# A change to a kernel

A Trainium2 kernel in Tile for eight cores. Each change is traced through the code before it is run; then its result is given, and at the end why.

## The inputs

From the reference program:

~~~python
kernel_name = 'mk_recurrent_d2_jaxref_r8_bce96d'
~~~

The reference program's inputs, by name, type and shape, before any split over the cores:

~~~text
L0_attn_x: bfloat16 [16, 256, 128]
L0_attn_w_qkv: bfloat16 [128, 384]
L0_attn_b_qkv: bfloat16 [384]
L0_attn_w_out: bfloat16 [128, 128]
L0_attn_b_out: bfloat16 [128]
L0_attn_w1_rpe: bfloat16 [1, 32]
L0_attn_b1_rpe: bfloat16 [32]
L0_attn_w2_rpe: bfloat16 [32, 16]
L0_attn_b2_rpe: bfloat16 [16]
L0_ffn_router_weight: bfloat16 [8, 128]
L0_ffn_router_bias: bfloat16 [8]
L0_ffn_gate_up_proj: bfloat16 [8, 128, 512]
L0_ffn_gate_up_bias: bfloat16 [8, 512]
L0_ffn_down_proj: bfloat16 [8, 256, 128]
L0_ffn_down_bias: bfloat16 [8, 128]
L1_attn_qk_w: bfloat16 [128, 256]
L1_attn_qk_b: bfloat16 [256]
L1_attn_v_w: bfloat16 [128, 128]
L1_attn_cproj_w: bfloat16 [128, 128]
L1_attn_resid_gain: bfloat16 [1, 16, 1, 1]
L1_attn_skip_gain: bfloat16 [1, 16, 1, 1]
L1_attn_centre_gain: bfloat16 [1, 16, 1, 1]
L1_ffn_W: bfloat16 [128, 128]
L1_ffn_b: bfloat16 [128]
L1_ffn_V_r: bfloat16 [128, 32]
L1_ffn_C: bfloat16 [128, 32]
~~~

## The kernel

This version passes the check below.

~~~python
import math
import numpy as np
import ml_dtypes
import concourse.bass as bass
from concourse import mybir
A = mybir.ActivationFunctionType
ALU = mybir.AluOpType
AX = mybir.AxisListType
BF = mybir.dt.bfloat16
F32 = mybir.dt.float32
F16 = mybir.dt.float16
F32R = mybir.dt.float32r
PSUM = bass.MemoryType.PSUM
NEG = -3.0e38
RT8 = math.sqrt(8.0)
SB2SB = True
NWARM = 11
def input_shard_spec():
    return {"L0_attn_x": (("core_a", "core_b", "hbm"), None, None)}
def _consts():
    d = 255.0 - np.arange(512, dtype=np.float64)
    rel = np.sign(d) * np.log1p(np.abs(d))
    relc = np.broadcast_to(rel.astype(np.float32), (32, 512)).copy()
    ident = np.eye(128, dtype=np.float32)
    i = np.arange(128)
    u = np.arange(224) - 96
    m_qk = np.where(u[None, :] > (i % 32)[:, None], NEG, 0.0).astype(np.float32)
    m_kq = np.where(u[None, :] < (i % 32)[:, None], NEG, 0.0).astype(np.float32)
    cb = np.concatenate([ident, m_qk, m_kq], axis=1).astype(ml_dtypes.bfloat16)
    k = np.arange(256)
    ut = np.where(k[:, None] <= k[None, :], -1.0 / (k[None, :] + 1.0), 0.0)
    ut = ut.reshape(2, 128, 256).transpose(1, 0, 2).reshape(128, 512).astype(np.float16)
    ones_pad = np.zeros((128, 160), np.float16)
    for g in range(4):
        ones_pad[:, 40 * g:40 * g + 8] = 1.0
    ch = np.concatenate([ut, ones_pad], axis=1)
    rep = (i % 32) // 8
    msk = np.stack([np.where(rep == 1, -1.0, 0.0), np.where(rep == 2, -1.0, 0.0)], axis=1)
    iota8 = np.broadcast_to(np.arange(8, dtype=np.float32), (128, 8))
    eps = np.full((128, 1), 1e-5)
    gm = (((i % 32) // 8)[:, None] == np.arange(4)[None, :]).astype(np.float64)
    cf = np.concatenate([ident, msk, iota8, eps, gm], axis=1).astype(np.float32)
    return relc, cb, ch, cf
def kernel(tc, ins, outs):
    nc = tc.nc
    out = outs[0]
    relc_n, cb_n, ch_n, cf_n = _consts()
    relc_d = nc.inline_tensor(relc_n, name="c_rel")
    cb_d = nc.inline_tensor(cb_n, name="c_bf")
    ch_d = nc.inline_tensor(ch_n, name="c_h")
    cf_d = nc.inline_tensor(cf_n, name="c_f")
    from contextlib import ExitStack
    ctx = ExitStack()
    W = ctx.enter_context(tc.tile_pool(name="wts", bufs=1))
    wk = ctx.enter_context(tc.tile_pool(name="work", bufs=3))
    dr = ctx.enter_context(tc.tile_pool(name="dram", bufs=1, space=bass.MemoryType.DRAM))
    pB = ctx.enter_context(tc.tile_pool(name="pB", bufs=8, space=PSUM))
    def T(shape, dt, name):
        return W.tile(shape, dt, name=name)
    def bank():
        return pB.tile([128, 512], F32, name="B")
    mm = nc.tensor.matmul
    tr = nc.tensor.transpose
    V = nc.vector
    S = nc.scalar
    G = nc.gpsimd
    ld = nc.sync.dma_start
    x = T([128, 2, 2, 128], BF, "x")
    rp = T([33, 18], BF, "rp")
    relc = T([32, 512], F32, "relc")
    cf = T([128, 143], F32, "cf")
    idf = cf[:, 0:128]
    nmq, nmk = cf[:, 128:129], cf[:, 129:130]
    iota8 = cf[:, 130:138]
    eps = cf[:, 138:139]
    gm = cf[:, 139:143]
    wqkv = T([128, 384], BF, "wqkv")
    rows = T([128, 1024], BF, "rows")
    cb = T([128, 576], BF, "cb")
    idb = cb[:, 0:128]
    m_qk, m_kq = cb[:, 128:352], cb[:, 352:576]
    rw = T([8, 128], BF, "rw")
    gub = T([8, 512], BF, "gub")
    dnb = T([8, 128], BF, "dnb")
    gup = T([128, 8, 512], BF, "gup")
    dwn = T([128, 8, 2, 128], BF, "dwn")
    wo = T([128, 128], BF, "wo")
    qkw = T([128, 256], BF, "qkw")
    vw = T([128, 128], BF, "vw")
    cw = T([128, 128], BF, "cw")
    fw = T([128, 128], BF, "fw")
    vc = T([128, 64], BF, "vc")
    gains = T([128, 3, 16], BF, "gains")
    qkb = T([128, 2], BF, "qkb")
    qkbf = T([128, 6], F32, "qkbf")
    idh = T([128, 128], F16, "idh")
    ch = T([128, 672], F16, "ch")
    onesp = ch[:, 512:672]
    V.memset(rows[:].bitcast(F32), 0.0)
    def row(lo, n, nm):
        ld(out=rows[0:1, lo:lo + n], in_=ins[nm].rearrange("(o j) -> o j", o=1))
    ld(out=x[:], in_=ins["L0_attn_x"].rearrange("b (p c) d -> p b c d", c=2))
    ld(out=rp[0:32, 0:1], in_=ins["L0_attn_w1_rpe"].rearrange("o j -> j o"))
    ld(out=rp[0:32, 1:2], in_=ins["L0_attn_b1_rpe"].rearrange("(j o) -> j o", o=1))
    ld(out=rp[0:32, 2:18], in_=ins["L0_attn_w2_rpe"][:, :])
    ld(out=rp[32:33, 2:18], in_=ins["L0_attn_b2_rpe"].rearrange("(o j) -> o j", o=1))
    nc.scalar.dma_start(out=relc[:], in_=relc_d[:, :])
    nc.scalar.dma_start(out=cf[:], in_=cf_d[:, :])
    nc.scalar.dma_start(out=wqkv[:], in_=ins["L0_attn_w_qkv"][:, :])
    row(0, 384, "L0_attn_b_qkv")
    ld(out=cb[:], in_=cb_d[:, :])
    ld(out=rw[:], in_=ins["L0_ffn_router_weight"][:, :])
    row(896, 8, "L0_ffn_router_bias")
    ld(out=gub[:], in_=ins["L0_ffn_gate_up_bias"][:, :])
    gsrc = ins["L0_ffn_gate_up_proj"].rearrange("e d n -> d e n")
    ld(out=gup[:, 0:2], in_=gsrc[:, 0:2])
    ld(out=gup[:, 2:8], in_=gsrc[:, 2:8])
    ld(out=dnb[:], in_=ins["L0_ffn_down_bias"][:, :])
    def late_loads():
        ld(out=dwn[:], in_=ins["L0_ffn_down_proj"].rearrange("e (p c) h -> p e c h", c=2))
        ld(out=ch[:], in_=ch_d[:, :])
        ld(out=wo[:], in_=ins["L0_attn_w_out"][:, :])
        row(384, 128, "L0_attn_b_out")
        row(512, 128, "L1_ffn_b")
        ld(out=qkb[:], in_=ins["L1_attn_qk_b"].rearrange("(c p) -> p c", p=128))
        ld(out=qkw[:], in_=ins["L1_attn_qk_w"][:, :])
        ld(out=vw[:], in_=ins["L1_attn_v_w"][:, :])
        ld(out=cw[:], in_=ins["L1_attn_cproj_w"][:, :])
        ld(out=fw[:], in_=ins["L1_ffn_W"][:, :])
        ld(out=vc[:, 0:32], in_=ins["L1_ffn_V_r"][:, :])
        ld(out=vc[:, 32:64], in_=ins["L1_ffn_C"][:, :])
        for gi, nm in enumerate(["resid", "skip", "centre"]):
            ld(out=gains[:, gi],
               in_=ins["L1_attn_%s_gain" % nm].rearrange("o h a b -> o (h a b)").broadcast_to([128, 16]))
    ones = T([128, 512], BF, "ones")
    G.memset(ones[:].bitcast(F32), float(np.array([0x3f803f80], np.uint32).view(np.float32)[0]))
    zeros = T([128, 128], BF, "zeros")
    G.memset(zeros[:], 0.0)
    def heat(banks, n):
        for bk in banks:
            mm(bk[:, 0:n], zeros[:], ones[:, 0:n], start=False, stop=False, skip_group_check=True)
    def preheat(bk, n):
        for _ in range(n):
            mm(bk[:, 256:512], zeros[:], ones[:, 0:256], start=True, stop=True, skip_group_check=True)
    negones = T([128, 128], BF, "negones")
    G.memset(negones[:], -1.0)
    hr = T([33, 512], F32, "hr")
    G.memset(hr[32:33, :], 1.0)
    wq_a = T([128, 4, 4, 4, 8], BF, "wqa")
    wk_a = T([128, 4, 4, 4, 8], BF, "wka")
    bq_a = T([128, 4, 4, 4, 8], BF, "bqa")
    bk_a = T([128, 4, 4, 4, 8], BF, "bka")
    for t in (wq_a, wk_a):
        V.memset(t[:].rearrange("d g r k i -> d (g r k i)").bitcast(F32), 0.0)
    for t in (bq_a, bk_a):
        G.memset(t[:].rearrange("d g r k i -> d (g r k i)").bitcast(F32), 0.0)
    mpad = T([128, 2, 4, 2, 4, 32], BF, "mpad")
    mpad1 = T([128, 2, 4, 2, 4, 32], BF, "mpad1")
    Vp = T([128, 2, 2, 4, 160], F16, "Vp")
    Vp1 = T([128, 2, 2, 4, 160], F16, "Vp1")
    phase_a = ctx.enter_context(ExitStack())
    phase_a.enter_context(tc.manual_schedule(engines={mybir.EngineType.Activation}))
    S.preload_act_table_set("natural_log_exp_and_others")
    wps = bank()
    for _ in range(NWARM):
        mm(wps[:], ones[:, 0:128], ones[:], start=True, stop=True)
    def ln_stats(b, src, st, mv):
        for c in range(2):
            V.bn_stats(st[:, b, c], src[:, b, c])
            V.bn_aggr(mv[:, b, c], st[:, b, c])
    st0 = T([128, 2, 2, 6], F32, "st0")
    mv0 = T([128, 2, 2, 2], F32, "mv0")
    rs0 = T([128, 2, 2], F32, "rs0")
    xn = T([128, 2, 2, 128], F32, "xn")
    xh = T([128, 2, 256], F16, "xh")
    xl = T([128, 2, 256], F16, "xl")
    for b in range(2):
        ln_stats(b, x, st0, mv0)
    rpf = T([33, 18], F32, "rpf")
    V.tensor_copy(rpf[0:32, 0:2], rp[0:32, 0:2])
    V.tensor_scalar(rpf[:, 2:18], rp[:, 2:18], RT8, None, ALU.mult)
    S.activation(hr[0:32, :], relc[:], A.Relu, bias=rpf[0:32, 1:2], scale=rpf[0:32, 0:1])
    gps = bank()
    mm(gps[0:16, :], rpf[:, 2:18], hr[:], start=True, stop=True)
    S.activation(rs0[:], mv0[:, :, :, 1], A.Ln, bias=eps)
    S.activation(rs0[:], rs0[:], A.Exp, scale=-0.5)
    ghl = T([16, 2, 512], BF, "ghl")
    S.activation(ghl[:, 0], gps[0:16, :], A.Copy)
    V.tensor_tensor(ghl[:, 1], gps[0:16, :], ghl[:, 0], ALU.subtract)
    hank = []
    if SB2SB:
        for g in range(4):
            w = T([128, 992], BF, "hank%d" % g)
            s = ghl[g:g + 1]
            ps_ = s.ap[0][0]
            src = bass.AP(s.tensor, s.offset, [[4 * ps_, 4], [1, 32], [1, 992]])
            ld(out=w[:], in_=src)
            hank.append(w)
    else:
        gd = dr.tile([16, 2, 512], BF, name="gd")
        ld(out=gd[:], in_=ghl[:])
        for g in range(4):
            w = T([128, 992], BF, "hank%d" % g)
            base = gd[g]
            src = bass.AP(base.tensor, base.offset, [[4096, 4], [1, 32], [1, 992]])
            ld(out=w[:], in_=src)
            hank.append(w)
    late_loads()
    for b in range(2):
        tp = bank()
        for c in range(2):
            V.tensor_scalar(xn[:, b, c], x[:, b, c], mv0[:, b, c, 0:1], rs0[:, b, c:c + 1], ALU.subtract, ALU.mult)
            tr(tp[:, c * 128:(c + 1) * 128], xn[:, b, c], idf)
        src_v = tp[:, 0:256].rearrange("d (c p) -> d c p", c=2)
        hv = xh[:, b].rearrange("d (p c) -> d c p", c=2)
        S.activation(hv, src_v, A.Copy)
        V.tensor_tensor(xl[:, b].rearrange("d (p c) -> d c p", c=2), src_v, hv, ALU.subtract)
    xh2 = xh[:].rearrange("d b t -> d (b t)")
    xl2 = xl[:].rearrange("d b t -> d (b t)")
    for rep in range(3):
        V.tensor_copy(wq_a[:, :, :, rep, :], wqkv[:, 0:128].rearrange("d (r g i) -> d g r i", r=4, g=4))
        V.tensor_copy(wk_a[:, :, :, rep, :], wqkv[:, 128:256].rearrange("d (r g i) -> d g r i", r=4, g=4))
        G.tensor_copy(bq_a[0:1, :, :, rep, :], rows[0:1, 0:128].rearrange("d (r g i) -> d g r i", r=4, g=4))
        G.tensor_copy(bk_a[0:1, :, :, rep, :], rows[0:1, 128:256].rearrange("d (r g i) -> d g r i", r=4, g=4))
    G.memset(bk_a[0:1, :, :, 3, 0:1], -1.0)
    zero32 = lambda t: G.memset(t, 0.0)
    zero32(mpad[:].rearrange("p b g t r i -> p (b g t r i)").bitcast(F32))
    zero32(Vp[:].rearrange("p b k r i -> p (b k r i)").bitcast(F32))
    zero32(mpad1[:].rearrange("p b g t r i -> p (b g t r i)").bitcast(F32))
    zero32(Vp1[:].rearrange("p b k r i -> p (b k r i)").bitcast(F32))
    dnb2 = T([8, 128], F16, "dnb2")
    rwT = T([128, 8], BF, "rwT")
    gb = T([128, 2, 2, 8], F32, "gb")
    lg = T([128, 4, 8], F32, "lg")
    t8 = T([128, 4, 8], F32, "t8")
    ix = T([128, 4, 8], mybir.dt.uint32, "ix")
    ixf = T([128, 4, 8], F32, "ixf")
    ex = T([128, 4, 8], F32, "ex")
    sm = T([128, 4], F32, "sm")
    mk = T([128, 4, 8], F32, "mk")
    cwt = T([128, 4, 8], F32, "cwt")
    cwT = T([8, 512], F16, "cwT")
    cwb = T([128, 8, 512], F16, "cwb")
    cwd = dr.tile([8, 512], F16, name="cwd")
    def router_logits():
        tps = bank()[:].bitcast(BF)
        tr(tps[:, 0:8], rw[:], idb[0:8, 0:8])
        for k, off in enumerate([0, 256]):
            for c in range(2):
                tr(tps[:, 8 + 16 * k + 8 * c:16 + 16 * k + 8 * c], gub[:, off + c:off + 256:2], idb[0:8, 0:8])
        V.tensor_copy(rwT[:], tps[:, 0:8])
        V.tensor_scalar(gb[:, 0], tps[:, 8:24].rearrange("p (c e) -> p c e", c=2), 1.702, None, ALU.mult)
        V.tensor_scalar(gb[:, 1], tps[:, 24:40].rearrange("p (c e) -> p c e", c=2), 1.0, None, ALU.add)
        lps = bank()
        for b in range(2):
            for c in range(2):
                o = lps[:, 16 * b + 8 * c:16 * b + 8 * c + 8]
                mm(o, xh[:, b, c:256:2], rwT[:], start=True, stop=False)
                mm(o, xl[:, b, c:256:2], rwT[:], start=False, stop=False)
                mm(o, ones[:, 0:128], rows[:, 896:904], start=False, stop=True)
        V.tensor_copy(lg[:], lps[:, 0:32].rearrange("p (t e) -> p t e", t=4))
        for t in range(4):
            V.max(t8[:, t], lg[:, t])
        V.tensor_tensor(ex[:], lg[:], t8[:, :, 0:1].broadcast_to([128, 4, 8]), ALU.subtract)
        S.activation(ex[:], ex[:], A.Exp)
        for t in range(4):
            V.max_index(ix[:, t], t8[:, t], lg[:, t])
        V.tensor_copy(ixf[:], ix[:])
        for t in range(4):
            V.tensor_scalar(mk[:, t], iota8, ixf[:, t, 0:1], None, ALU.is_equal)
            V.scalar_tensor_tensor(mk[:, t], iota8, ixf[:, t, 1:2], mk[:, t], ALU.is_equal, ALU.add)
        V.tensor_reduce(out=sm[:], in_=ex[:], axis=AX.X, op=ALU.add)
        V.reciprocal(sm[:], sm[:])
        V.tensor_tensor(cwt[:], ex[:], mk[:], ALU.mult)
        V.tensor_tensor(cwt[:], cwt[:], sm[:].unsqueeze(2).broadcast_to([128, 4, 8]), ALU.mult)
    def router_bc():
        ps = bank()
        for t in range(4):
            tr(ps[0:8, 128 * t:128 * t + 128], cwt[:, t], idf)
        cv = cwT[:].rearrange("e (b p c) -> e b c p", b=2, c=2)
        V.tensor_scalar(cv, ps[0:8, :].rearrange("e (b c p) -> e b c p", b=2, c=2), 1.0 / 1.702, None, ALU.mult)
        V.tensor_scalar(dnb2[:], dnb[:], 1.702, None, ALU.mult)
        ld(out=cwd[:], in_=cwT[:])
        ld(out=cwb[:], in_=bass.AP(cwd[:].tensor, cwd[:].offset, [[0, 128], [512, 8], [1, 512]]))
    Qa = [T([128, 2, 256], F32R, "qa%d" % g) for g in range(4)]
    Ka = [T([128, 2, 256], F32R, "ka%d" % g) for g in range(4)]
    def proj(g):
        for which in range(2):
            wa, ba = (wq_a, bq_a) if which == 0 else (wk_a, bk_a)
            ps = bank()
            lw = wa[:, g].rearrange("d r k i -> d (r k i)")
            lb = ba[:, g].rearrange("d r k i -> d (r k i)")
            rev = slice(None, None, -1) if which == 0 else slice(None)
            mm(ps[:], lw, xh[:, :, rev], start=True, stop=False)
            mm(ps[:], lw, xl[:, :, rev], start=False, stop=False)
            mm(ps[:], lb, ones[:], start=False, stop=True)
            hi = wk.tile([128, 512], F32R, name="qkhi", bufs=2)
            S.activation(hi[:], ps[:], A.Copy)
            dst = (Qa if which == 0 else Ka)[g]
            V.scalar_tensor_tensor(dst[:].rearrange("p b t -> p (b t)"), hi[:].bitcast(F32), nmq if which == 0 else nmk, ps[:], ALU.mult, ALU.add)
    def vproj():
        for b in range(2):
            ps = bank()
            for kt in range(2):
                o = ps[:, 128 * kt:128 * kt + 128]
                mm(o, xh[:, b, 128 * kt:128 * kt + 128], wqkv[:, 256:384], start=True, stop=False)
                mm(o, ones[:, 0:128], rows[:, 256:384], start=False, stop=True)
            for kt in range(2):
                V.tensor_copy(
                    Vp[:, b, kt].rearrange("p r (g i) -> p r g i", g=4)[:, :, :, 0:8],
                    ps[:, 128 * kt:128 * kt + 128].rearrange("p (r g i) -> p r g i", r=4, g=4))
    def id32(r):
        return idb[32 * r:32 * r + 32, 32 * r:32 * r + 32]
    ALL = ((0, 1, 2, 3),)
    HALF = ALL
    def bias_mm(banks, g, rs):
        for a in range(2):
            for j in range(4):
                for r in rs:
                    w = hank[g][32 * r:32 * r + 32, 512 * a + 32 * j:512 * a + 32 * j + 384]
                    src = bass.AP(w.tensor, w.offset, [list(w.ap[0]), [128, 2], [1, 256]])
                    mm(banks[r][32 * j:32 * j + 32, :].rearrange("p (k t) -> p k t", k=2), id32(r), src,
                       start=False, stop=(a == 1), skip_group_check=True)
    def mask_mm(banks, mt):
        for j in range(4):
            for r in range(4):
                ps = banks[r][32 * j:32 * j + 32, 0:384]
                dst = bass.AP(ps.tensor, ps.offset, [list(ps.ap[0]), [256, 2], [1, 128]])
                src = mt[32 * r:32 * r + 32, 96 - 32 * j:224 - 32 * j].unsqueeze(1).broadcast_to([32, 2, 128])
                mm(dst, id32(r), src, start=False, stop=True, skip_group_check=True)
    bk = {}
    def p1_l0(b, g, parts=HALF):
        banks = [bank() for _ in range(4)]
        q, k = Qa[g], Ka[g]
        for rs in parts:
            for qt in range(2):
                for r in rs:
                    p0 = 32 * r
                    mm(banks[r][:, 256 * qt:256 * qt + 256], q[p0:p0 + 32, b, 128 * qt:128 * qt + 128], k[p0:p0 + 32, b, :],
                       start=(qt == 0), stop=False, skip_group_check=True)
            bias_mm(banks, g, rs)
            if b == 0 and g == 3:
                heat([banks[r] for r in rs], 512)
        bk[b, g] = banks
    def rd_l0(b, g):
        banks = bk[b, g]
        for r in range(4):
            V.tensor_reduce(out=mpad[:, b, g, :, r, 24], in_=banks[r][:].rearrange("p (t k) -> p t k", t=2), axis=AX.X, op=ALU.max)
    def pass1_l0(b, g):
        p1_l0(b, g, ALL)
        rd_l0(b, g)
    mts = {}
    def m_rows(key, mp, b, g2):
        ps = bank()[:].bitcast(BF)
        for i in range(2):
            for qt in range(2):
                tr(ps[:, 256 * i + 128 * qt:256 * i + 128 * qt + 128], mp[:, b, g2 + i, qt].rearrange("p r i -> p (r i)"), idb)
        for i in range(2):
            V.tensor_tensor(Qa[g2 + i][:, b], Qa[g2 + i][:, b].bitcast(F32), ps[:, 256 * i:256 * i + 256], ALU.add)
    pts = {}
    def qk2_l0(b, g, hot=0):
        banks = [bank() for _ in range(4)]
        q, k = Qa[g], Ka[g]
        for rs in HALF:
            for kt in range(2):
                for r in rs:
                    p0 = 32 * r
                    mm(banks[r][:, 256 * kt:256 * kt + 256], k[p0:p0 + 32, b, 128 * kt:128 * kt + 128], q[p0:p0 + 32, b, :],
                       start=(kt == 0), stop=False, skip_group_check=True)
                    if hot and kt == 0 and r < 3:
                        heat([banks[r]] * (1, 1, 3)[r], 256)
            bias_mm(banks, g, rs)
        bk["q", b, g] = banks
    def ep(key, lo=0, hi=4):
        for r in range(lo, hi):
            pt = wk.tile([128, 512], F16, name="pt", bufs=24)
            S.activation(pt[:], bk[key][r][:], A.Exp, scale=1.0 / RT8)
            pts.setdefault(key, []).append(pt)
    def pv_l0(b, g, O):
        tiles = pts["q", b, g]
        for kt in range(2):
            for r in range(4):
                st = (g == 0 and kt == 0)
                rhs = tiles[r][:, 256 * kt:256 * kt + 256]
                mm(O[32 * r:32 * r + 32, 0:256], Vp[:, b, kt, r, 32 * g:32 * g + 32], rhs, start=st,
                   stop=(g == 3 and kt == 1), skip_group_check=True)
            for r in range(4):
                rhs = tiles[r][:, 256 * kt:256 * kt + 256]
                mm(O[32 * r:32 * r + 32, 256:512], onesp[:, 32 * g:32 * g + 32], rhs, start=False,
                   stop=(g == 3 and kt == 1), skip_group_check=True)
    OT = T([128, 2, 256], F16, "OT")
    def recip(O):
        rc = wk.tile([128, 256], F32, name="rc", bufs=2)
        S.activation(rc[:], O[:, 256:512], A.Ln)
        S.activation(rc[:], rc[:], A.Exp, scale=-1.0)
        return rc
    def rcp(O):
        return recip(O)
    def ot0(b, O, rc):
        V.tensor_tensor(OT[:, b, ::-1], O[:, 0:256], rc[:], ALU.mult)
    act = T([128, 8, 2, 512], F16, "act")
    gg = T([128, 2, 2, 128], F32, "gg")
    z7 = 7.0 * 1.702
    glu7 = z7 / (1.0 + math.exp(-z7))
    gls, ubs = {}, {}
    def moe_up(e):
        gl = wk.tile([128, 2, 512], F16, name="gl", bufs=6)
        ub = wk.tile([128, 2, 512], F16, name="ub", bufs=6)
        for c in range(2):
            ps = bank()
            mm(ps[:], gup[:, e, c:256:2], xh2, start=True, stop=True)
            S.activation(gl[:, c], ps[:], A.Silu, bias=gb[:, 0, c, e:e + 1], scale=1.702)
        for c in range(2):
            ps = bank()
            mm(ps[:], gup[:, e, 256 + c:512:2], xh2, start=True, stop=True)
            S.activation(ub[:, c], ps[:], A.Identity, bias=gb[:, 1, c, e:e + 1])
        gls[e], ubs[e] = gl, ub
    def moe_weight(e):
        gl, ub = gls[e], ubs[e]
        V.tensor_scalar(gl[:], gl[:], glu7, None, ALU.min)
        V.tensor_scalar(ub[:], ub[:], -6.0, 8.0, ALU.max, ALU.min)
        (G if e in (1, 3) else V).tensor_tensor(gl[:], gl[:], cwb[:, e].unsqueeze(1).broadcast_to([128, 2, 512]), ALU.mult)
        (G if e < 7 else V).tensor_tensor(act[:, e], ub[:], gl[:], ALU.mult)
    def sig_exp(sg):
        S.activation(sg, sg, A.Exp, scale=-1.0)
        S.activation(sg, sg, A.Ln, bias=1.0)
        S.activation(sg, sg, A.Exp, scale=-1.0)
    sg0 = [T([128, 256], F32, "sg0_%d" % b) for b in range(2)]
    Y = {}
    def moe_down(b, h):
        if h == 0:
            Y[b] = bank()
        ps = Y[b]
        if h == 0:
            for c in range(2):
                o = ps[:, 128 * c:128 * c + 128]
                mm(o, cwT[:, 256 * b + c:256 * b + 256:2], dnb2[:], start=(c == 0), stop=False, skip_group_check=True)
        for e in range(4 * h, 4 * h + 4):
            for c in range(2):
                o = ps[:, 128 * c:128 * c + 128]
                for ci in range(2):
                    mm(o, act[:, e, ci, 256 * b + c:256 * b + 256:2], dwn[:, e, ci], start=False,
                       stop=(e == 7 and ci == 1), skip_group_check=True)
    def moe_y(b):
        V.tensor_copy(gg[:, b].rearrange("p c d -> p (c d)"), Y[b][:, 0:256])
        V.tensor_scalar(sg0[b][:], gg[:, b].rearrange("p c d -> p (c d)"), -44.0, None, ALU.max)
    def gate_mul(b):
        f = gg[:, b].rearrange("p c d -> p (c d)")
        V.tensor_tensor(f, f, sg0[b][:], ALU.mult)
    x1 = T([128, 2, 2, 128], F32, "x1")
    def resid_pe(b, n=0):
        ps = bank()
        preheat(ps, n)
        for c in range(2):
            o = ps[:, 128 * c:128 * c + 128]
            mm(o, OT[:, b, c:256:2], wo[:], start=True, stop=False)
            mm(o, ones[:, 0:128], rows[:, 384:512], start=False, stop=True)
        return ps
    def resid_v(b, ps):
        t = wk.tile([128, 2, 128], F32, name="r0")
        V.tensor_tensor(t[:], gg[:, b], ps[:, 0:256].rearrange("p (c d) -> p c d", c=2), ALU.mult)
        V.tensor_tensor(x1[:, b], t[:], x[:, b], ALU.add)
        ln_stats(b, x1, st1, mv1)
    vct = T([32, 256], BF, "vct")
    vsk = T([128, 2, 128], F16, "vsk")
    weff = T([128, 128], BF, "weff")
    def l1_weights():
        V.tensor_copy(qkbf[:, 0:2], qkb[:])
        V.tensor_scalar(qkbf[:, 2:6], gm, qkbf[:, 1:2], None, ALU.mult)
        G.tensor_copy(idh[:], idf)
        vct_ps = bank()[:].bitcast(BF)
        tr(vct_ps[0:32, 0:128], vc[:, 0:32], idb)
        tr(vct_ps[0:32, 128:256], vc[:, 32:64], idb)
        V.tensor_copy(vct[:], vct_ps[0:32, 0:256])
        we_ps = bank()
        mm(we_ps[:, 0:128], fw[:], idb, start=True, stop=False)
        mm(we_ps[:, 0:128], vct[:, 0:128], vct[:, 128:256], start=False, stop=True)
        for i in range(2):
            G.tensor_tensor(vsk[:, i].rearrange("p (h i) -> p h i", i=8), vw[:].rearrange("p (h i) -> p h i", i=8),
                            gains[:, 1 + i].unsqueeze(2).broadcast_to([128, 16, 8]), ALU.mult)
        V.tensor_copy(weff[:], we_ps[:, 0:128])
    zh = T([128, 2, 256], F16, "zh")
    QK1 = [T([128, 5, 256], F32R, "qk1_%d" % b) for b in range(2)]
    Vs1 = T([128, 2, 2, 128], F16, "Vs1")
    g1 = T([128, 2, 2, 128], F32, "g1")
    st1 = T([128, 2, 2, 6], F32, "st1")
    mv1 = T([128, 2, 2, 2], F32, "mv1")
    rs1 = T([128, 2, 2], F32, "rs1")
    zn = T([128, 2, 2, 128], F16, "zn")
    def rs_a(b):
        S.activation(rs1[:, b], mv1[:, b, :, 1], A.Ln, bias=eps)
        S.activation(rs1[:, b], rs1[:, b], A.Exp, scale=-0.5)
    def zn_v(b):
        for c in range(2):
            V.tensor_scalar(zn[:, b, c], x1[:, b, c], mv1[:, b, c, 0:1], rs1[:, b, c:c + 1], ALU.subtract, ALU.mult)
    def zt_pe(b, n=0):
        tp = bank()
        preheat(tp, n)
        tp = tp[:].bitcast(F16)
        for c in range(2):
            tr(tp[:, c * 128:(c + 1) * 128], zn[:, b, c], idh[:])
        return tp
    def zh_v(b, tp):
        V.tensor_copy(zh[:, b].rearrange("d (p c) -> d c p", c=2), tp[:, 0:256].rearrange("d (c p) -> d c p", c=2))
    def qk1_pe(b, two=False, n=0):
        ps = bank()
        if two:
            pa = bank()
            for _ in range(n):
                mm(pa[:, 0:256], zeros[:], ones[:, 0:256], start=True, stop=True, skip_group_check=True)
        mm(ps[:, 0:256], qkw[:, 0:128], zh[:, b], start=True, stop=True)
        mm(ps[:, 256:512], qkw[:, 128:256], zh[:, b], start=True, stop=True)
        if not two:
            return ps
        mm(pa[:, 256:512], qkw[:, 128:256], zh[:, b], start=True, stop=True)
        return ps, pa
    def qk1_v(b, ps, i):
        if i == 0:
            V.tensor_scalar(QK1[b][:, 0], ps[:, 0:256], qkbf[:, 0:1], None, ALU.add)
        else:
            V.tensor_scalar(QK1[b][:, i], ps[:, 256:512], qkbf[:, 1:2], gm[:, i - 1:i], ALU.add, ALU.mult)
    def qk1_a(b, ps, i):
        if i == 0:
            S.activation(QK1[b][:, 0], ps[:, 0:256], A.Identity, bias=qkbf[:, 0:1])
        else:
            S.activation(QK1[b][:, i], ps[:, 256:512], A.Identity, bias=qkbf[:, 1 + i:2 + i], scale=gm[:, i - 1:i])
    def v_pe(b):
        ps = bank()
        for kt in range(2):
            zk = zh[:, b, 128 * kt:128 * kt + 128]
            mm(ps[:, 128 * kt:128 * kt + 128], zk, vw[:], start=True, stop=True)
            mm(ps[:, 256 + 128 * kt:384 + 128 * kt], zk, vsk[:, 1], start=True, stop=True)
        return ps
    def v_v(b, ps):
        for kt in range(2):
            V.tensor_tensor(
                Vp1[:, b, kt].rearrange("p r (g i) -> p r g i", g=4)[:, :, :, 0:8],
                ps[:, 128 * kt:128 * kt + 128].rearrange("p (r g i) -> p r g i", r=4, g=4),
                gains[:, 0].rearrange("p (r g) -> p r g", r=4).unsqueeze(3).broadcast_to([128, 4, 4, 8]), ALU.mult)
        S.activation(Vs1[:, b].rearrange("p k d -> p (k d)"), ps[:, 256:512], A.Copy)
    sk = T([128, 2, 256], F16, "sk")
    def skip_pe(b):
        ps = bank()
        mm(ps[:, 0:256], Vs1[:, b, 0], ch[:, 0:256], start=True, stop=False)
        mm(ps[:, 0:256], Vs1[:, b, 1], ch[:, 256:512], start=False, stop=False)
        mm(ps[:, 0:256], vsk[:, 0], zh[:, b], start=False, stop=True)
        return ps
    def skip_a(b, ps):
        S.activation(sk[:, b], ps[:, 0:256], A.Copy)
    sg1 = T([128, 512], F32, "sg1")
    g1f = g1[:].rearrange("p b c d -> p (b c d)")
    def gate_pe():
        ps = bank()
        for b in range(2):
            for c in range(2):
                o = ps[:, 256 * b + 128 * c:256 * b + 128 * c + 128]
                mm(o, zh[:, b, c:256:2], weff[:], start=True, stop=False)
                mm(o, ones[:, 0:128], rows[:, 512:640], start=False, stop=True)
        return ps
    def gate_v(ps):
        S.activation(g1f, ps[:], A.Copy)
    def gate_max():
        V.tensor_scalar(sg1[:], g1f, -44.0, None, ALU.max)
    def diag(bk, j, u):
        v = bk[32 * j:32 * j + 32, :]
        if u == 0:
            return v.rearrange("p (n t) -> p n t", t=128)
        return v.rearrange("p (n k t) -> p n k t", k=2, t=128)[:, :, 1]
    def mask_l1(banks, mt, u, rs):
        for j in range(4):
            for r in rs:
                src = mt[32 * r:32 * r + 32, 96 - 32 * j:224 - 32 * j].unsqueeze(1).broadcast_to([32, 4 if u == 0 else 2, 128])
                mm(diag(banks[r], j, u), id32(r), src, start=False, stop=True, skip_group_check=True)
    def p1_l1(b, u):
        banks = [bank() for _ in range(4)]
        q, k = QK1[b][:, 0], QK1[b]
        for rs in HALF:
            for r in rs:
                p0 = 32 * r
                if u == 0:
                    mm(banks[r][:].rearrange("p (g t) -> p g t", g=4), q[p0:p0 + 32, 0:128], k[p0:p0 + 32, 1:5, 0:128],
                       start=True, stop=False, skip_group_check=True)
                else:
                    mm(banks[r][:].rearrange("p (g t) -> p g t", g=2), q[p0:p0 + 32, 128:256], k[p0:p0 + 32, 2 * u - 1:2 * u + 1, :],
                       start=True, stop=False, skip_group_check=True)
            mask_l1(banks, m_qk, u, rs)
        bk[1, b, u] = banks
    def rd_l1(b, u, lo=0, hi=4):
        banks = bk[1, b, u]
        for r in range(lo, hi):
            if u == 0:
                V.tensor_reduce(out=mpad1[:, b, :, 0, r, 0], in_=banks[r][:].rearrange("p (g t) -> p g t", g=4), axis=AX.X, op=ALU.max)
            else:
                V.tensor_reduce(out=mpad1[:, b, 2 * u - 2:2 * u, 1, r, 0], in_=banks[r][:].rearrange("p (g t) -> p g t", g=2),
                                axis=AX.X, op=ALU.max)
    def mr1(b, u, n=0):
        ps = bank()
        preheat(ps, n)
        ps = ps[:].bitcast(BF)
        gs = range(4) if u == 0 else range(2 * u - 2, 2 * u)
        for i, g in enumerate(gs):
            tr(ps[:, 128 * i:128 * i + 128], mpad1[:, b, g, min(u, 1)].rearrange("p r i -> p (r i)"), idb)
        return ps
    def mr1_v(b, u, ps):
        n = 4 if u == 0 else 2
        mt = wk.tile([128, n, 128], BF, name="mt%d" % n, bufs=n // 2 if n == 4 else 3)
        V.tensor_copy(mt[:].rearrange("p g q -> p (g q)"), ps[:, 0:128 * n])
        mts[1, b, u] = mt
    def mr1_a(b, u, ps):
        n = 4 if u == 0 else 2
        mt = wk.tile([128, n, 128], BF, name="mt%d" % n, bufs=n // 2 if n == 4 else 3)
        S.activation(mt[:].rearrange("p g q -> p (g q)"), ps[:, 0:128 * n], A.Copy)
        mts[1, b, u] = mt
    def qf1(b, u, hot=0):
        mt = mts[1, b, u]
        banks = [bank() for _ in range(4)]
        q, k = QK1[b][:, 0], QK1[b]
        for rs in HALF:
            for n in range(4):
                for r in rs:
                    p0 = 32 * r
                    g, kt = (n, 0) if u == 0 else (2 * u - 2 + n // 2, n % 2)
                    qs = slice(0, 128) if u == 0 else slice(128, 256)
                    mm(banks[r][:, 128 * n:128 * n + 128], k[p0:p0 + 32, 1 + g, 128 * kt:128 * kt + 128], q[p0:p0 + 32, qs],
                       start=(n == 0), stop=False, skip_group_check=True)
            heat([banks[rs[1]]] * hot, 512)
            for r in rs:
                p0 = 32 * r
                if u == 0:
                    mm(banks[r][:].rearrange("p (g t) -> p g t", g=4), negones[p0:p0 + 32, :], mt[p0:p0 + 32], start=False,
                       stop=False, skip_group_check=True)
                else:
                    mm(banks[r][:].rearrange("p (g k t) -> p g k t", g=2, k=2), negones[p0:p0 + 32, :],
                       mt[p0:p0 + 32].unsqueeze(2).broadcast_to([32, 2, 2, 128]), start=False, stop=False,
                       skip_group_check=True)
            mask_l1(banks, m_kq, u, rs)
        bk["q1", b, u] = banks
    def pv_l1(b, u, O):
        tiles = pts["q1", b, u]
        q0 = 0 if u == 0 else 128
        for n in range(4):
            g, kt = (n, 0) if u == 0 else (2 * u - 2 + n // 2, n % 2)
            for r in range(4):
                rhs = tiles[r][:, 128 * n:128 * n + 128]
                mm(O[32 * r:32 * r + 32, q0:q0 + 128], Vp1[:, b, kt, r, 32 * g:32 * g + 32], rhs, start=(u == 0 and n == 0),
                   stop=False, skip_group_check=True)
            for r in range(4):
                rhs = tiles[r][:, 128 * n:128 * n + 128]
                mm(O[32 * r:32 * r + 32, 256 + q0:384 + q0], onesp[:, 32 * g:32 * g + 32], rhs, start=False,
                   stop=(u == 2 and n == 3), skip_group_check=True)
    x2 = T([128, 2, 256], BF, "x2")
    every = [T([128, 8, 256], BF, "every%d" % b) for b in range(2)]
    def o1_v(b, O, rc):
        o1 = wk.tile([128, 256], F16, name="o1", bufs=2)
        V.tensor_tensor(o1[:], O[:, 0:256], rc[:], ALU.mult)
        return o1
    def out0(b):
        ps = bank()
        for c in range(2):
            mm(ps[:, 128 * c:128 * c + 128], sk[:, b, c:256:2], cw[:], start=(c == 0), stop=False, skip_group_check=True)
        return ps
    def out1(b, ps, o1):
        for c in range(2):
            mm(ps[:, 128 * c:128 * c + 128], o1[:, c:256:2], cw[:], start=False, stop=(c == 1), skip_group_check=True)
    def fin_v(b, ps):
        t = wk.tile([128, 256], F32, name="fin", bufs=2)
        V.tensor_tensor(t[:], ps[:, 0:256], g1[:, b].rearrange("p c d -> p (c d)"), ALU.mult)
        V.tensor_tensor(x2[:, b], t[:], x1[:, b].rearrange("p c d -> p (c d)"), ALU.add)
    def gather(b):
        with tc.collective(replica_groups=[list(range(8))], shared_outs=[every[b][:]], sems=1) as cc:
            (recv,) = cc.sems
            cc.remote_dma_broadcast_einops(every[b][:], x2[:, b], remote_sem=recv, repeat="R p f -> S p R f")
            cc.wait_inc(recv, 16, acquire=[every[b][:]])
        ld(out=out[b:16:2].rearrange("r (p c) d -> p r (c d)", c=2), in_=every[b][:])
    proj(0)
    router_logits()
    S.preload_act_table_set("silu_and_others")
    pass1_l0(0, 0)
    proj(1)
    moe_up(0)
    router_bc()
    moe_up(1)
    pass1_l0(0, 1)
    proj(2)
    moe_up(2)
    moe_weight(0)
    moe_up(3)
    pass1_l0(0, 2)
    proj(3)
    moe_up(4)
    moe_weight(1)
    moe_weight(2)
    moe_up(5)
    pass1_l0(0, 3)
    m_rows(0, mpad, 0, 0)
    moe_weight(3)
    moe_weight(4)
    moe_up(6)
    vproj()
    m_rows(0, mpad, 0, 2)
    moe_up(7)
    pre = S.preload_act_table_set("natural_log_exp_and_others")
    phase_a.close()
    ctx.enter_context(tc.issue_after(pre.ins))
    l1_weights()
    ET = mybir.EngineType
    ctx.enter_context(tc.manual_schedule(engines={ET.PE, ET.DVE, ET.Activation}))
    Q0 = lambda b, g: ("q", b, g)
    Q1 = lambda b, u: ("q1", b, u)
    qk2_l0(0, 0)
    p1_l0(1, 0)
    ep(Q0(0, 0))
    rd_l0(1, 0)
    qk2_l0(0, 1, 2)
    moe_weight(5)
    ep(Q0(0, 1))
    p1_l0(1, 1)
    rd_l0(1, 1)
    moe_weight(6)
    qk2_l0(0, 2)
    ep(Q0(0, 2))
    p1_l0(1, 2)
    rd_l0(1, 2)
    qk2_l0(0, 3)
    m_rows(0, mpad, 1, 0)
    moe_weight(7)
    ep(Q0(0, 3))
    p1_l0(1, 3)
    rd_l0(1, 3)
    qk2_l0(1, 0)
    ep(Q0(1, 0))
    O0 = bank()
    pv_l0(0, 0, O0)
    pv_l0(0, 1, O0)
    moe_down(0, 0)
    m_rows(0, mpad, 1, 2)
    qk2_l0(1, 1)
    moe_down(0, 1)
    moe_y(0)
    pv_l0(0, 2, O0)
    pv_l0(0, 3, O0)
    ep(Q0(1, 1))
    sig_exp(sg0[0][:])
    rc = rcp(O0)
    gate_mul(0)
    ot0(0, O0, rc)
    qk2_l0(1, 2)
    rps = resid_pe(0)
    O1 = bank()
    pv_l0(1, 0, O1)
    resid_v(0, rps)
    ep(Q0(1, 2))
    qk2_l0(1, 3)
    moe_down(1, 0)
    rs_a(0)
    zn_v(0)
    tp = zt_pe(0)
    zh_v(0, tp)
    pv_l0(1, 1, O1)
    kps, kpa = qk1_pe(0, True)
    ep(Q0(1, 3))
    qk1_v(0, kps, 0)
    qk1_v(0, kps, 1)
    qk1_v(0, kps, 2)
    qk1_a(0, kpa, 3)
    qk1_a(0, kpa, 4)
    moe_down(1, 1)
    moe_y(1)
    pv_l0(1, 2, O1)
    p1_l1(0, 0)
    pv_l0(1, 3, O1)
    sig_exp(sg0[1][:])
    rc = rcp(O1)
    rd_l1(0, 0, 0, 2)
    gate_mul(1)
    ot0(1, O1, rc)
    p1_l1(0, 1)
    rps = resid_pe(1)
    rd_l1(0, 0, 2, 3)
    resid_v(1, rps)
    rd_l1(0, 0, 3, 4)
    rs_a(1)
    mt = mr1(0, 0, 13)
    mr1_a(0, 0, mt)
    zn_v(1)
    tp = zt_pe(1, 2)
    zh_v(1, tp)
    rd_l1(0, 1, 0, 1)
    kps, kpa = qk1_pe(1, True, 6)
    qk1_v(1, kps, 0)
    qk1_v(1, kps, 1)
    qk1_a(1, kpa, 2)
    qk1_a(1, kpa, 3)
    qk1_a(1, kpa, 4)
    rd_l1(0, 1, 1, 4)
    qf1(0, 0, 3)
    ep(Q1(0, 0))
    p1_l1(0, 2)
    mt = mr1(0, 1, 6)
    mr1_a(0, 1, mt)
    qf1(0, 1, 3)
    rd_l1(0, 2)
    ep(Q1(0, 1))
    p1_l1(1, 0)
    mt = mr1(0, 2)
    rd_l1(1, 0, 0, 1)
    mr1_v(0, 2, mt)
    rd_l1(1, 0, 1, 4)
    qf1(0, 2, 3)
    ep(Q1(0, 2))
    p1_l1(1, 1)
    mt = mr1(1, 0)
    gps1 = gate_pe()
    gate_v(gps1)
    rd_l1(1, 1, 0, 1)
    mr1_v(1, 0, mt)
    rd_l1(1, 1, 1, 3)
    gate_max()
    rd_l1(1, 1, 3, 4)
    qf1(1, 0, 3)
    ep(Q1(1, 0))
    p1_l1(1, 2)
    mt = mr1(1, 1)
    vps0 = v_pe(0)
    rd_l1(1, 2, 0, 1)
    mr1_v(1, 1, mt)
    rd_l1(1, 2, 1, 4)
    qf1(1, 1, 3)
    sig_exp(sg1[:])
    ep(Q1(1, 1))
    vps1 = v_pe(1)
    mt = mr1(1, 2)
    mr1_v(1, 2, mt)
    v_v(0, vps0)
    v_v(1, vps1)
    qf1(1, 2, 1)
    O0 = bank()
    pv_l1(0, 0, O0)
    pv_l1(0, 1, O0)
    pv_l1(0, 2, O0)
    ep(Q1(1, 2), 0, 3)
    V.tensor_tensor(g1f, g1f, sg1[:], ALU.mult)
    sps = skip_pe(0)
    V.tensor_copy(sk[:, 0], sps[:, 0:256])
    sps = skip_pe(1)
    V.tensor_copy(sk[:, 1], sps[:, 0:256])
    rc = rcp(O0)
    ep(Q1(1, 2), 3, 4)
    o1 = o1_v(0, O0, rc)
    O1 = bank()
    pv_l1(1, 0, O1)
    pv_l1(1, 1, O1)
    ops = out0(0)
    out1(0, ops, o1)
    fin_v(0, ops)
    gather(0)
    ops = out0(1)
    pv_l1(1, 2, O1)
    rc = rcp(O1)
    o1 = o1_v(1, O1, rc)
    out1(1, ops, o1)
    fin_v(1, ops)
    gather(1)
    ctx.close()
~~~

## The check

Each version is built for the chip and then run in the instruction-level simulator with its race detector on. The run must end, and the outputs must be finite and agree with the reference within bounds. A version can fail by a data race, a semaphore race, a deadlock, NaN or inf, wrong values, a read of memory that it has not written, or a refusal by the build. The simulator fills memory that was never written with NaN and refuses most reads of bytes that still belong to an earlier tile. Tile gives a tile its slot at its first write; tiles of one tag take their slots in the order in which the code first writes them, while other ready work may be reordered; a deadlock over slots is found when the kernel is built.

## Change 1, to the kernel above

~~~diff
--- before.py
+++ after.py
@@ -11,7 +11,7 @@
 F16 = mybir.dt.float16
 F32R = mybir.dt.float32r
 PSUM = bass.MemoryType.PSUM
-NEG = -3.0e38
+BIG = 3.0e38
 RT8 = math.sqrt(8.0)
 SB2SB = True
 NWARM = 11
@@ -24,9 +24,8 @@
     ident = np.eye(128, dtype=np.float32)
     i = np.arange(128)
     u = np.arange(224) - 96
-    m_qk = np.where(u[None, :] > (i % 32)[:, None], NEG, 0.0).astype(np.float32)
-    m_kq = np.where(u[None, :] < (i % 32)[:, None], NEG, 0.0).astype(np.float32)
-    cb = np.concatenate([ident, m_qk, m_kq], axis=1).astype(ml_dtypes.bfloat16)
+    m_qk = np.where(u[None, :] > (i % 32)[:, None], BIG, 0.0).astype(np.float32)
+    cb = np.concatenate([ident, m_qk], axis=1).astype(ml_dtypes.bfloat16)
     k = np.arange(256)
     ut = np.where(k[:, None] <= k[None, :], -1.0 / (k[None, :] + 1.0), 0.0)
     ut = ut.reshape(2, 128, 256).transpose(1, 0, 2).reshape(128, 512).astype(np.float16)
@@ -38,7 +37,7 @@
     msk = np.stack([np.where(rep == 1, -1.0, 0.0), np.where(rep == 2, -1.0, 0.0)], axis=1)
     iota8 = np.broadcast_to(np.arange(8, dtype=np.float32), (128, 8))
     eps = np.full((128, 1), 1e-5)
-    gm = (((i % 32) // 8)[:, None] == np.arange(4)[None, :]).astype(np.float64)
+    gm = (((i % 32) // 8)[:, None] == np.arange(4)[None, :]).astype(np.float64) / -RT8
     cf = np.concatenate([ident, msk, iota8, eps, gm], axis=1).astype(np.float32)
     return relc, cb, ch, cf
 def kernel(tc, ins, outs):
@@ -76,9 +75,9 @@
     gm = cf[:, 139:143]
     wqkv = T([128, 384], BF, "wqkv")
     rows = T([128, 1024], BF, "rows")
-    cb = T([128, 576], BF, "cb")
+    cb = T([128, 352], BF, "cb")
     idb = cb[:, 0:128]
-    m_qk, m_kq = cb[:, 128:352], cb[:, 352:576]
+    m_qk = cb[:, 128:352]
     rw = T([8, 128], BF, "rw")
     gub = T([8, 512], BF, "gub")
     dnb = T([8, 128], BF, "dnb")
@@ -142,8 +141,6 @@
     def preheat(bk, n):
         for _ in range(n):
             mm(bk[:, 256:512], zeros[:], ones[:, 0:256], start=True, stop=True, skip_group_check=True)
-    negones = T([128, 128], BF, "negones")
-    G.memset(negones[:], -1.0)
     hr = T([33, 512], F32, "hr")
     G.memset(hr[32:33, :], 1.0)
     wq_a = T([128, 4, 4, 4, 8], BF, "wqa")
@@ -155,7 +152,7 @@
     for t in (bq_a, bk_a):
         G.memset(t[:].rearrange("d g r k i -> d (g r k i)").bitcast(F32), 0.0)
     mpad = T([128, 2, 4, 2, 4, 32], BF, "mpad")
-    mpad1 = T([128, 2, 4, 2, 4, 32], BF, "mpad1")
+    nm1 = T([128, 2, 3, 4, 4], F32, "nm1")
     Vp = T([128, 2, 2, 4, 160], F16, "Vp")
     Vp1 = T([128, 2, 2, 4, 160], F16, "Vp1")
     phase_a = ctx.enter_context(ExitStack())
@@ -226,7 +223,6 @@
     zero32 = lambda t: G.memset(t, 0.0)
     zero32(mpad[:].rearrange("p b g t r i -> p (b g t r i)").bitcast(F32))
     zero32(Vp[:].rearrange("p b k r i -> p (b k r i)").bitcast(F32))
-    zero32(mpad1[:].rearrange("p b g t r i -> p (b g t r i)").bitcast(F32))
     zero32(Vp1[:].rearrange("p b k r i -> p (b k r i)").bitcast(F32))
     dnb2 = T([8, 128], F16, "dnb2")
     rwT = T([128, 8], BF, "rwT")
@@ -587,54 +583,35 @@
         bk[1, b, u] = banks
     def rd_l1(b, u, lo=0, hi=4):
         banks = bk[1, b, u]
+        n = 4 if u == 0 else 2
         for r in range(lo, hi):
-            if u == 0:
-                V.tensor_reduce(out=mpad1[:, b, :, 0, r, 0], in_=banks[r][:].rearrange("p (g t) -> p g t", g=4), axis=AX.X, op=ALU.max)
-            else:
-                V.tensor_reduce(out=mpad1[:, b, 2 * u - 2:2 * u, 1, r, 0], in_=banks[r][:].rearrange("p (g t) -> p g t", g=2),
-                                axis=AX.X, op=ALU.max)
-    def mr1(b, u, n=0):
+            V.tensor_reduce(out=nm1[:, b, u, r, 0:n], in_=banks[r][:].rearrange("p (g t) -> p g t", g=n), axis=AX.X, op=ALU.min)
+    Pq = {}
+    def ep1(b, u, lo=0, hi=4):
+        banks = bk[1, b, u]
+        n = 4 if u == 0 else 2
+        w = 512 // n
+        for r in range(lo, hi):
+            p = wk.tile([128, 512], F16, name="pq", bufs=8)
+            for i in range(n):
+                S.activation(p[:, w * i:w * i + w], banks[r][:, w * i:w * i + w], A.Exp, scale=-1.0, bias=nm1[:, b, u, r, i:i + 1])
+            Pq[b, u, r] = p
+    def tp1(b, u, h, n=0):
         ps = bank()
         preheat(ps, n)
-        ps = ps[:].bitcast(BF)
-        gs = range(4) if u == 0 else range(2 * u - 2, 2 * u)
-        for i, g in enumerate(gs):
-            tr(ps[:, 128 * i:128 * i + 128], mpad1[:, b, g, min(u, 1)].rearrange("p r i -> p (r i)"), idb)
+        ps = ps[:].bitcast(F16)
+        for i in range(2):
+            for k in range(4):
+                c = 512 * i + 128 * k
+                tr(ps[:, c:c + 128], Pq[b, u, 2 * h + i][:, 128 * k:128 * k + 128], idh[:])
         return ps
-    def mr1_v(b, u, ps):
-        n = 4 if u == 0 else 2
-        mt = wk.tile([128, n, 128], BF, name="mt%d" % n, bufs=n // 2 if n == 4 else 3)
-        V.tensor_copy(mt[:].rearrange("p g q -> p (g q)"), ps[:, 0:128 * n])
-        mts[1, b, u] = mt
-    def mr1_a(b, u, ps):
-        n = 4 if u == 0 else 2
-        mt = wk.tile([128, n, 128], BF, name="mt%d" % n, bufs=n // 2 if n == 4 else 3)
-        S.activation(mt[:].rearrange("p g q -> p (g q)"), ps[:, 0:128 * n], A.Copy)
-        mts[1, b, u] = mt
-    def qf1(b, u, hot=0):
-        mt = mts[1, b, u]
-        banks = [bank() for _ in range(4)]
-        q, k = QK1[b][:, 0], QK1[b]
-        for rs in HALF:
-            for n in range(4):
-                for r in rs:
-                    p0 = 32 * r
-                    g, kt = (n, 0) if u == 0 else (2 * u - 2 + n // 2, n % 2)
-                    qs = slice(0, 128) if u == 0 else slice(128, 256)
-                    mm(banks[r][:, 128 * n:128 * n + 128], k[p0:p0 + 32, 1 + g, 128 * kt:128 * kt + 128], q[p0:p0 + 32, qs],
-                       start=(n == 0), stop=False, skip_group_check=True)
-            heat([banks[rs[1]]] * hot, 512)
-            for r in rs:
-                p0 = 32 * r
-                if u == 0:
-                    mm(banks[r][:].rearrange("p (g t) -> p g t", g=4), negones[p0:p0 + 32, :], mt[p0:p0 + 32], start=False,
-                       stop=False, skip_group_check=True)
-                else:
-                    mm(banks[r][:].rearrange("p (g k t) -> p g k t", g=2, k=2), negones[p0:p0 + 32, :],
-                       mt[p0:p0 + 32].unsqueeze(2).broadcast_to([32, 2, 2, 128]), start=False, stop=False,
-                       skip_group_check=True)
-            mask_l1(banks, m_kq, u, rs)
-        bk["q1", b, u] = banks
+    def cp1(b, u, h, ps, eng):
+        pt = wk.tile([128, 1024], F16, name="pk", bufs=12)
+        if eng == 0:
+            V.tensor_copy(pt[:], ps)
+        else:
+            S.activation(pt[:], ps, A.Copy)
+        pts.setdefault(("q1", b, u), []).extend([pt[:, 0:512], pt[:, 512:1024]])
     def pv_l1(b, u, O):
         tiles = pts["q1", b, u]
         q0 = 0 if u == 0 else 128
@@ -777,83 +754,94 @@
     p1_l1(0, 1)
     rps = resid_pe(1)
     rd_l1(0, 0, 2, 3)
+    ep1(0, 0, 0, 2)
     resid_v(1, rps)
     rd_l1(0, 0, 3, 4)
     rs_a(1)
-    mt = mr1(0, 0, 13)
-    mr1_a(0, 0, mt)
+    ep1(0, 0, 2, 4)
     zn_v(1)
     tp = zt_pe(1, 2)
     zh_v(1, tp)
-    rd_l1(0, 1, 0, 1)
-    kps, kpa = qk1_pe(1, True, 6)
+    rd_l1(0, 1, 0, 2)
+    t0 = tp1(0, 0, 0)
+    kps, kpa = qk1_pe(1, True, 0)
+    t1 = tp1(0, 0, 1)
+    cp1(0, 0, 0, t0, 0)
     qk1_v(1, kps, 0)
     qk1_v(1, kps, 1)
+    ep1(0, 1, 0, 1)
+    cp1(0, 0, 1, t1, 1)
     qk1_a(1, kpa, 2)
     qk1_a(1, kpa, 3)
     qk1_a(1, kpa, 4)
-    rd_l1(0, 1, 1, 4)
-    qf1(0, 0, 3)
-    ep(Q1(0, 0))
+    rd_l1(0, 1, 2, 4)
+    ep1(0, 1, 1, 4)
     p1_l1(0, 2)
-    mt = mr1(0, 1, 6)
-    mr1_a(0, 1, mt)
-    qf1(0, 1, 3)
-    rd_l1(0, 2)
-    ep(Q1(0, 1))
-    p1_l1(1, 0)
-    mt = mr1(0, 2)
-    rd_l1(1, 0, 0, 1)
-    mr1_v(0, 2, mt)
-    rd_l1(1, 0, 1, 4)
-    qf1(0, 2, 3)
-    ep(Q1(0, 2))
-    p1_l1(1, 1)
-    mt = mr1(1, 0)
+    rd_l1(0, 2, 0, 2)
+    t0 = tp1(0, 1, 0)
+    t1 = tp1(0, 1, 1)
+    cp1(0, 1, 0, t0, 0)
+    rd_l1(0, 2, 2, 4)
+    ep1(0, 2, 0, 2)
+    cp1(0, 1, 1, t1, 1)
+    ep1(0, 2, 2, 4)
     gps1 = gate_pe()
     gate_v(gps1)
-    rd_l1(1, 1, 0, 1)
-    mr1_v(1, 0, mt)
-    rd_l1(1, 1, 1, 3)
     gate_max()
-    rd_l1(1, 1, 3, 4)
-    qf1(1, 0, 3)
-    ep(Q1(1, 0))
-    p1_l1(1, 2)
-    mt = mr1(1, 1)
+    p1_l1(1, 0)
+    rd_l1(1, 0, 0, 2)
+    t0 = tp1(0, 2, 0)
+    t1 = tp1(0, 2, 1)
+    cp1(0, 2, 0, t0, 0)
+    rd_l1(1, 0, 2, 4)
+    sig_exp(sg1[:])
+    ep1(1, 0, 0, 2)
+    cp1(0, 2, 1, t1, 1)
+    ep1(1, 0, 2, 4)
     vps0 = v_pe(0)
-    rd_l1(1, 2, 0, 1)
-    mr1_v(1, 1, mt)
-    rd_l1(1, 2, 1, 4)
-    qf1(1, 1, 3)
-    sig_exp(sg1[:])
-    ep(Q1(1, 1))
     vps1 = v_pe(1)
-    mt = mr1(1, 2)
-    mr1_v(1, 2, mt)
     v_v(0, vps0)
     v_v(1, vps1)
-    qf1(1, 2, 1)
+    p1_l1(1, 1)
+    rd_l1(1, 1, 0, 2)
+    t0 = tp1(1, 0, 0)
+    t1 = tp1(1, 0, 1)
+    cp1(1, 0, 0, t0, 0)
+    rd_l1(1, 1, 2, 4)
+    ep1(1, 1, 0, 2)
+    cp1(1, 0, 1, t1, 1)
+    ep1(1, 1, 2, 4)
+    sps0 = skip_pe(0)
+    sps1 = skip_pe(1)
+    V.tensor_tensor(g1f, g1f, sg1[:], ALU.mult)
+    V.tensor_copy(sk[:, 0], sps0[:, 0:256])
+    V.tensor_copy(sk[:, 1], sps1[:, 0:256])
+    p1_l1(1, 2)
+    rd_l1(1, 2, 0, 2)
     O0 = bank()
     pv_l1(0, 0, O0)
     pv_l1(0, 1, O0)
     pv_l1(0, 2, O0)
-    ep(Q1(1, 2), 0, 3)
-    V.tensor_tensor(g1f, g1f, sg1[:], ALU.mult)
-    sps = skip_pe(0)
-    V.tensor_copy(sk[:, 0], sps[:, 0:256])
-    sps = skip_pe(1)
-    V.tensor_copy(sk[:, 1], sps[:, 0:256])
     rc = rcp(O0)
-    ep(Q1(1, 2), 3, 4)
+    t0 = tp1(1, 1, 0)
+    t1 = tp1(1, 1, 1)
+    cp1(1, 1, 0, t0, 0)
+    rd_l1(1, 2, 2, 4)
+    ep1(1, 2, 0, 2)
+    cp1(1, 1, 1, t1, 1)
+    ep1(1, 2, 2, 4)
     o1 = o1_v(0, O0, rc)
-    O1 = bank()
-    pv_l1(1, 0, O1)
-    pv_l1(1, 1, O1)
     ops = out0(0)
     out1(0, ops, o1)
     fin_v(0, ops)
     gather(0)
+    t0 = tp1(1, 2, 0)
+    O1 = bank()
+    pv_l1(1, 0, O1)
+    t1 = tp1(1, 2, 1)
+    cp1(1, 2, 0, t0, 0)
+    cp1(1, 2, 1, t1, 1)
+    pv_l1(1, 1, O1)
     ops = out0(1)
     pv_l1(1, 2, O1)
     rc = rcp(O1)
~~~

### Trace

1. The diff, hunk by hunk.
 - Constants: `NEG` becomes `BIG = 3.0e38`, `m_kq` goes, and `gm` is divided by `-RT8`.
 - `cb` shrinks from 576 to 352 columns, `negones` goes, and `mpad1` gives way to `nm1`, `[128, 2, 3, 4, 4]` F32.
 - The `zero32` of `mpad1` goes.
 - `rd_l1` reduces with min into `nm1`.
 - `mr1`, `mr1_v`, `mr1_a`, `qf1` go. `ep1` (tag `pq`, bufs 8), `tp1` (one PSUM bank of tag `B`) and `cp1` (tag `pk`, bufs 12) come in.
 - The second-layer order is rewritten around them.

2. Constants. `cb` holds 128 + 224 = 352 columns, and `m_qk = cb[:, 128:352]` fits. `m_kq`, `negones`, `mpad1` and `NEG` were used in level 1 only through the removed functions and `_consts`, so no name is left dangling. `mask_l1(banks, m_qk, u, rs)` remains in `p1_l1`.

3. Sign and scale. Is `gm` applied once? `qk1_v` computes `(ps + b) * gm`. `qk1_a` computes `gm * ps + qkbf[:, 1 + i]`, and `qkbf[:, 2:6]` is already `gm * b`, so both give `-k / RT8`. The banks hold -s/RT8, with about +3e38 where the key lies after the query. The min is -max(s)/RT8. `A.Exp, scale=-1.0, bias=nm1` gives exp((s - max)/RT8). A masked element becomes exp(-3e38), which is 0. 3e38 is finite in bf16, and identity zeros times it are 0. The arithmetic closes.

4. Indices of `nm1`. For u = 0, `n` is 4 and `nm1[:, b, 0, r, 0:4]` is written, then read at i = 0..3 over 128 columns each. For u = 1, 2, `n` is 2, `0:2` is written, and i = 0, 1 read over 256 columns. Every element read was written by the `rd_l1` of the same r: `ep1(0, 1, 0, 1)` follows `rd_l1(0, 1, 0, 2)`, and `ep1(0, 1, 1, 4)` follows `rd_l1(0, 1, 2, 4)`. Closed.

5. Transposes. `ps[:].bitcast(F16)` has 1024 columns, exactly one 2 KiB bank. `c = 512 * i + 128 * k` runs from 0 to 896, so the last write ends at 1024. Output is F16 from F16 input with `idh`, unit step and even runs, where the Trainium skill's PSUM page places each element at its own address. The transposes overwrite, so a cleared bit from a neighbour does no harm. `cp1` reads all 1024 columns, all written. VectorE and ScalarE may both read PSUM at 2 bytes.

6. Order in `pts`. `cp1` with h = 0 appends r = 0, 1; h = 1 appends r = 2, 3. All six pairs are called in that order. In `pv_l1`, for u = 0, block n is group n, kt 0; for u = 1, n = 3 is group 1, kt 1, which is columns 384:512 of the bank written from `k[..., 1 + 1, 128:256]`. This agrees with `p1_l1`'s two groups of 256 keys. Values are right.

7. Do the PSUM slots close into a cycle? At `p1_l1(0, 1)`: four banks of (0,0) and four of (0,1), with `O1` freed by `ot0(1, O1, rc)`, which needs no later PE work. `resid_pe(1)` needs one bank more; `ep1(0, 0, 0, 2)` frees two, and on ScalarE it stands ahead of `rs_a(1)`, needing only `rd_l1(0, 0, 0, 2)`. Next, four banks of (0,1), `t0`, `kps`, `kpa`, `t1` make 8, and zt's bank is freed by `zh_v`. `p1_l1(0, 2)` waits for `ep1(0, 1, ...)`, whose reductions need no later PE work. The middle: (1,0) four, `t0`, `t1`, `vps0`, `vps1` make 8. Later: (1,1) four, `t0`, `t1`, `sps0`, `sps1` make 8. Near the end: (1,2) four, `O0`, `t0`, `t1` make 7. No cycle appears.

8. Slots of `pq`: (0,0) and (0,1) take 8. `ep1(0, 2, 0, 2)` reuses those of (0,0), whose transposes stand earlier on PE. `pk`: 6 pairs times 2 tiles = 12, so no slot is ever reused. No cycle here.

9. SBUF growth. `pk` is 1024 × 2 B = 2048 B, times 12 = 24576. `pq` is 1024 B × 8 = 8192. `nm1` is 384. Removed: `mpad1` 4096, `mt4` 2 × 1024, `mt2` 3 × 512, `negones` 256, `cb` 448; together 8384. Net growth is 24768 B. The `pt` tag keeps `bufs=24`, because `ep` still serves level 0. The growth is large, so the total must be formed.

10. Total per partition, with 32 B padding.
 - `x` to `ones`/`zeros`/`hr`: 27808 (with `gup` 8192, `dwn` 4096, `rows`, `relc`, `hr` 2048 each, `ch` 1344).
 - `wq_a`, `wk_a`, `bq_a`, `bk_a` 4096; `mpad` 4096; `nm1` 384; `Vp`, `Vp1` 10240. Sum 46624.
 - `st0` to the `hank` tiles: 14336 (`hank` 4 × 1984). Sum 60960.
 - Router tiles: 10560 (`cwb` 8192, `cwT` 1024). Sum 71520.
 - `Qa`, `Ka`: 16384. Sum 87904.
 - `OT` 1024, `act` 16384, `gg` 2048, `sg0` 2048, `x1` 2048, `vct` 512, `vsk` 512, `weff` 256: 24832. Sum 112736.
 - `zh`, `QK1` 10240, `Vs1`, `g1`, `st1`, `mv1`, `rs1`, `zn`, `sk`, `sg1`, `x2`, `every` 8192: 27808. Sum 140544.
 - Work pool: `qkhi` 4096, `pt` 24576, `rc` 2048, `gl` 12288, `ub` 12288, `r0` 3072, `pq` 8192, `pk` 24576, `o1` 1024, `fin` 2048: 94208.
 - Grand total 234752 B.

11. Against the limit: the Trainium skill's SBUF page gives 224 KiB active, 229376 B, and about 208 KiB, 212992 B, usable after the descriptor scratch. 234752 exceeds both, the usable size by 21760 B and even the bare memory by 5376 B. The same sum for the former version is 234752 - 24768 = 209984 B, under 212992 by 3008 B, which agrees with its being built.

12. Could slots be shared across tags, so that the sum overstates? Both SBUF pools, `wts` and `work`, are entered on `ctx` and stay open until `ctx.close()`. Without `offset=`, slots are shared only within one tag, and `pk`, `pq` and `pt` are distinct names. Nothing printed lets `pk` take over the dead `gl`, `ub` or `act` bytes.

13. Weighing. Masks, signs, indices and PSUM order hold, so the data path would give right values if it ran. The space total is over on every schedule and is met while the kernel is built, before any run. The forecast is a refusal for lack of SBUF space, caused by the `pk` tag with 12 slots and `pq` with 8 beside the unreduced `pt`.

Verdict before the run: the build refuses it (chance of passing: 10 in 100).

### Result

The version was refused by the build.

~~~text
ValueError: Not enough space for pool "work" with 92 kb per partition, max_allocated=0 in MemoryType.SB. There was 70.59375 kb per partition left
Pool allocated at kernel.py:64
~~~

## Trying a fix

Steps 10 and 11 found it: pool "work" wants 94208 B, the message's 92 kb, against 70.59375 kb, 72288 B, left. The excess is 21920 B. The `pk` tag's 24576 B sets it off; `cp1` can take the `pt` slots that the first layer has finished with.

~~~diff
--- before.py
+++ after.py
@@ -607,10 +607,11 @@
         return ps
     def cp1(b, u, h, ps, eng):
-        pt = wk.tile([128, 1024], F16, name="pk", bufs=12)
-        if eng == 0:
-            V.tensor_copy(pt[:], ps)
-        else:
-            S.activation(pt[:], ps, A.Copy)
-        pts.setdefault(("q1", b, u), []).extend([pt[:, 0:512], pt[:, 512:1024]])
+        for i in range(2):
+            pt = wk.tile([128, 512], F16, name="pt", bufs=24)
+            if eng == 0:
+                V.tensor_copy(pt[:], ps[:, 512 * i:512 * i + 512])
+            else:
+                S.activation(pt[:], ps[:, 512 * i:512 * i + 512], A.Copy)
+            pts.setdefault(("q1", b, u), []).append(pt)
     def pv_l1(b, u, O):
         tiles = pts["q1", b, u]
~~~

Without `pk` the work pool needs 94208 - 24576 = 69632 B, 68 kb, below 70.59375 kb. The second layer takes exactly 24 `pt` tiles. Every reader of the first layer's 32 tiles stands earlier on PE than `tp1(0, 0, 0)`, so no slot waits on a later `pv_l1`. The append order stays r = 0 to 3. The remaining risk is a PSUM slot cycle or a value fault that the refusal hid; the bank order shows none. Chance of passing: 86 in 100.

The patched version passed the check.

The run confirms that the work pool fits and that the rest of the change passes with this `cp1`; the patched version was not run on a chip. The patch cures the fault for the check. It keeps `ep1`, `tp1` and the `pq` tag, and gives up `cp1`'s single copy of 1024 columns: twelve copies become twenty-four of 512, into slots that must wait for the first layer's readers.

## Why change 1 failed

Without `offset=`, Tile shares slots only within a tag, and every tag of an open pool counts at once, whether or not its data is dead. The kernel's own pools show it: `work` stays open until `ctx.close()`, so the finished `gl` and `ub` still count. Before the change both layers' exponentials were made by `ep` in the one tag `pt`, so the second layer's took slots that the first had finished with.

On a chip. The build refuses this version, so no program exists and nothing reaches a chip.

The trace in hindsight. The forecast was right, and by the right cause. Steps 9 to 12 decided it. Step 2 is false in "only through the removed functions and `_consts`": `mpad1` was also used by `rd_l1`, which is rewritten, and by a `zero32` line. Step 11's "by 21760 B" takes 212992 B as the limit. The message leaves 72288 B for the pool, so the shortfall is 21920 B; with step 10's 140544 B for `wts`, the space is 212832 B, and the former version's margin of "3008 B" becomes 2848 B. The pass of the patched version bears out steps 3 to 8 as far as the check goes: those lines are unchanged apart from the two `pt` tiles in `cp1`, which replace step 8's `pk`.

To carry over. When a change adds tags, slots or wider tiles to a pool that stays open, add up every tag's bytes times its `bufs`, counting tags whose data is already dead, and compare with what the other open pools leave.
